# A change to a kernel

A Trainium2 kernel in Tile. Each change is traced through the code before it is run; then its result is given, and at the end why.

## The inputs

From the reference program:

~~~python
kernel_name = 'mk_prb_d1_jaxref_r4_4aa810'
~~~

The reference program's inputs, by name, type and shape:

~~~text
L0_attn_hidden_states: float32 [4, 1024, 512]
L0_attn_Wq: float32 [512, 2048]
L0_attn_bq: float32 [2048]
L0_attn_Wcmp: float32 [512, 1]
L0_attn_bcmp: float32 [1]
L0_attn_Wk: float32 [512, 128]
L0_attn_bk: float32 [128]
L0_attn_Wv: float32 [512, 128]
L0_attn_bv: float32 [128]
L0_attn_Wlk: float32 [512, 2048]
L0_attn_blk: float32 [2048]
L0_attn_Wlv: float32 [512, 2048]
L0_attn_blv: float32 [2048]
L0_attn_qn_w: float32 [128]
L0_attn_kn_w: float32 [128]
L0_attn_Wo: float32 [2048, 512]
L0_attn_bo: float32 [512]
L0_ffn_input2: float32 [512, 512]
L0_ffn_scale: float32 []
L0_ffn_scale1: float32 []
~~~

## The kernel

This version passes the check below.

~~~python
import math
from contextlib import ExitStack
import numpy as np
import concourse.bass as bass
import concourse.tile as tile
from concourse import mybir
from concourse.bass import ds, ts
from concourse.masks import make_identity
from concourse._compat import with_exitstack
F32 = mybir.dt.float32
BF16 = mybir.dt.bfloat16
U32 = mybir.dt.uint32
AF = mybir.ActivationFunctionType
ALU = mybir.AluOpType
AX = mybir.AxisListType
P = 128
D = 128
RATIO = 4
ROPE = 64
HALF = ROPE // 2
BLK = 32
NB = P // BLK
EPS_LN = 1e-5
EPS_RMS = 1e-6
NEG = -1e30
TAKEN = 3e38
TAKEN_FROM = 1e38
FP8_MIN_NORMAL = 2.0**-6
FP8_OVERFLOW = 1.1 * 2.0**119
@with_exitstack
def kernel_body(
    ctx: ExitStack,
    tc: tile.TileContext,
    hidden: bass.AP,
    Wq: bass.AP,
    bq: bass.AP,
    Wcmp: bass.AP,
    bcmp: bass.AP,
    Wk: bass.AP,
    bk: bass.AP,
    Wv: bass.AP,
    bv: bass.AP,
    Wlk: bass.AP,
    blk: bass.AP,
    Wlv: bass.AP,
    blv: bass.AP,
    qn_w: bass.AP,
    kn_w: bass.AP,
    Wo: bass.AP,
    bo: bass.AP,
    input2: bass.AP,
    scale: bass.AP,
    scale1: bass.AP,
    rope: bass.AP,
    rows: bass.AP,
    out: bass.AP,
):
    nc = tc.nc
    B, S, HID = hidden.shape
    NH = Wq.shape[1] // D
    KK = HID // P
    NCH = S // P
    NU = NH // 2
    NE = P // RATIO
    NT = B * NCH
    NN = NT * NU
    assert S // RATIO <= 2 * P and NU == 8 and HID == 512
    const = ctx.enter_context(tc.tile_pool(name="const", bufs=1))
    work = ctx.enter_context(tc.tile_pool(name="work", bufs=2))
    dram = ctx.enter_context(tc.tile_pool(name="dram", bufs=2, space=bass.MemoryType.DRAM))
    psum = ctx.enter_context(tc.tile_pool(name="psum", bufs=2, space=bass.MemoryType.PSUM))
    def blocks(v):
        return v.rearrange("p (b i) -> p b i", i=BLK)
    def scratch(name, shape=(P, 512), dtype=F32):
        return work.tile(list(shape), dtype, tag="scratch", name=name, bufs=3)
    def pp(name):
        return psum.tile([P, 512], F32, tag="pp", name=name, bufs=2)
    ctx.enter_context(tc.manual_schedule())
    x_tiles, angles = {}, {}
    def load_x(t, purpose):
        b, c = divmod(t, NCH)
        xt = work.tile([P, HID], F32, tag="x", name=f"x_{purpose}_{t}")
        nc.sync.dma_start(xt, hidden[b, ts(c, P), :])
        x_tiles[purpose, t] = xt
    def load_angles(t):
        c = t % NCH
        cs = work.tile([P, ROPE], F32, tag="cs", name=f"cs_{t}")
        nc.sync.dma_start(cs, rope[ts(c, P), :])
        cse = work.tile([NE, ROPE], F32, tag="cse", name=f"cse_{t}")
        nc.sync.dma_start(
            cse, rope.rearrange("(n r) f -> n r f", r=RATIO)[ts(c, NE), RATIO - 1, :]
        )
        angles[t] = (cs, cse)
    wqk_sb = [const.tile([P, KK, 512], F32, name=f"wqk_{u}") for u in range(NU)]
    wlv_sb = [const.tile([P, KK, 256], F32, name=f"wlv_{u}") for u in range(NU)]
    wo_sb = [const.tile([P, 2, HID], F32, name=f"wo_{u}") for u in range(NU)]
    def load_wqk(u, engine):
        for i, w in enumerate((Wq, Wlk)):
            engine.dma_start(
                wqk_sb[u][:, :, ts(i, 256)], w[:, ts(u, 256)].rearrange("(k p) n -> p k n", p=P)
            )
    def load_wlv(u, engine):
        engine.dma_start(wlv_sb[u], Wlv[:, ts(u, 256)].rearrange("(k p) n -> p k n", p=P))
    def load_wo(u, engine):
        engine.dma_start(wo_sb[u], Wo[ts(u, 256), :].rearrange("(h p) n -> p h n", p=P))
    load_x(0, "norm")
    load_wqk(0, nc.sync)
    load_x(1, "norm")
    load_angles(0)
    wkv_sb = const.tile([P, KK, 2 * D + 1], F32, name="wkv_sb")
    nc.sync.dma_start(wkv_sb[:, :, 0:D], Wk.rearrange("(k p) n -> p k n", p=P))
    nc.sync.dma_start(wkv_sb[:, :, D : 2 * D], Wv.rearrange("(k p) n -> p k n", p=P))
    load_wlv(0, nc.sync)
    load_wqk(1, nc.sync)
    load_angles(1)
    load_wlv(1, nc.sync)
    load_wqk(2, nc.sync)
    load_wlv(2, nc.sync)
    with nc.allow_non_contiguous_dma(reason="512 words once"):
        nc.scalar.dma_start(
            wkv_sb[:, :, 2 * D : 2 * D + 1], Wcmp.rearrange("(k p) o -> p k o", p=P)
        )
    bias_f = work.tile([P, 1024], F32, tag="probT", name="bias_f", bufs=1)[0:BLK, 0:512]
    nc.vector.memset(bias_f, 0.0)
    nc.scalar.dma_start(bias_f[0:NU, 0:256], bq.rearrange("(u n) -> u n", u=NU))
    nc.scalar.dma_start(bias_f[0:NU, 256:512], blk.rearrange("(u n) -> u n", u=NU))
    bkv_sb = const.tile([NE, 2 * D], F32, name="bkv_sb")
    nc.scalar.dma_start(bkv_sb[:, 0:D], bk.partition_broadcast(NE))
    nc.scalar.dma_start(bkv_sb[:, D : 2 * D], bv.partition_broadcast(NE))
    norm_w = const.tile([P, 2, D], F32, name="norm_w")
    nc.scalar.dma_start(norm_w[:, 0, :], qn_w.partition_broadcast(P))
    nc.scalar.dma_start(norm_w[:, 1, :], kn_w.partition_broadcast(P))
    blv_n = work.tile([P, 2, P], F32, tag="cT", name="blv_n", bufs=1)[0:NH, 0, :]
    nc.scalar.dma_start(blv_n, blv.rearrange("(h d) -> h d", h=NH))
    bcmp_sb = const.tile([P, 1], F32, name="bcmp_sb")
    nc.scalar.dma_start(bcmp_sb, bcmp.partition_broadcast(P))
    scales = const.tile([P, 2], F32, name="scales")
    nc.scalar.dma_start(scales[:, 0:1], scale.partition_broadcast(P))
    nc.scalar.dma_start(scales[:, 1:2], scale1.partition_broadcast(P))
    nhalf = const.tile([P, 4], F32, name="nhalf")
    nc.vector.memset(nhalf, -0.5)
    logits = const.tile([P, BLK], F32, name="logits")
    nc.vector.memset(logits, 0.0)
    picks = const.tile([P, NE], F32, name="picks")
    ident = const.tile([P, P], F32, name="ident")
    make_identity(nc, ident)
    ident_b = const.tile([P, P], BF16, name="ident_b")
    inv = const.tile([P, 1], F32, name="inv")
    bias_b = const.tile([P, 512], BF16, name="bias_b")
    nc.vector.memset(bias_b, 0.0)
    sel = const.tile([P, NU], BF16, name="sel")
    mask_b = const.tile([P, 2 * P + NE], BF16, name="mask_b")
    bo_sb = const.tile([P, HID], F32, name="bo_sb")
    blvT = const.tile([P, NH], F32, name="blvT")
    def small_constants():
        nc.vector.tensor_scalar(
            norm_w[:, 0, :], norm_w[:, 0, :], 1.0 / math.sqrt(D), None, ALU.mult
        )
        part = work.tile([P, 1024], F32, tag="probB", name="part", bufs=1).bitcast(BF16)
        part = part[0:BLK, 0:512]
        nc.vector.tensor_copy(bias_b[0:BLK, :], bias_f)
        nc.vector.tensor_tensor(bias_f, bias_f, bias_b[0:BLK, :], ALU.subtract)
        nc.vector.tensor_copy(part, bias_f)
        nc.vector.tensor_copy(bias_b[BLK : 2 * BLK, :], part)
        nc.vector.tensor_tensor(bias_f, bias_f, part, ALU.subtract)
        nc.vector.tensor_copy(bias_b[2 * BLK : 3 * BLK, :], bias_f)
        nc.vector.tensor_tensor(
            sel, ident[:, 0:NU], ident[:, BLK : BLK + NU], ALU.add
        )
        nc.vector.tensor_tensor(
            sel, sel, ident[:, 2 * BLK : 2 * BLK + NU], ALU.add
        )
    def pick_tokens():
        nc.gpsimd.memset(picks, 1.0)
        for base, step, mult in ((0, -RATIO, 1), (RATIO - 1, RATIO, -1)):
            nc.gpsimd.affine_select(
                out=picks,
                in_=picks,
                compare_op=ALU.is_ge,
                fill=0.0,
                base=base,
                pattern=[[step, NE]],
                channel_multiplier=mult,
            )
    def masks():
        mask_f = scratch("mask_f")
        nc.gpsimd.memset(mask_f[:, 0 : 2 * P + NE], 0.0)
        for cols, step, base, mult in (
            (ds(0, P), 1, 0, -1),
            (ds(P, P), -1, 0, 1),
            (ds(2 * P, NE), -RATIO, 1 - RATIO, 1),
        ):
            n = NE if step == -RATIO else P
            nc.gpsimd.affine_select(
                out=mask_f[:, cols],
                in_=mask_f[:, cols],
                compare_op=ALU.is_ge,
                fill=NEG,
                base=base,
                pattern=[[step, n]],
                channel_multiplier=mult,
            )
        nc.vector.tensor_copy(mask_b, mask_f[:, 0 : 2 * P + NE])
    def late_constants():
        nc.scalar.dma_start(bo_sb, bo.partition_broadcast(P))
        nc.vector.tensor_tensor(inv, scales[:, 0:1], scales[:, 1:2], ALU.mult)
        nc.vector.reciprocal(inv, inv)
        bp = pp("blvT_ps")
        nc.tensor.transpose(bp[:, 0:NH], blv_n, ident[:NH, :NH])
        nc.scalar.activation(blvT, bp[:, 0:NH], AF.Copy, scale=0.5)
    def quantize(dst, src, scalar, tag):
        v = scratch(f"qv_{tag}") if tag[0] == "x" else src
        m = scratch(f"qm_{tag}")
        nc.vector.tensor_scalar(v, src, scalar, None, ALU.mult)
        nc.vector.tensor_scalar(
            m.bitcast(U32), v.bitcast(U32), 0x7F800000, None, ALU.bitwise_and
        )
        nc.vector.tensor_scalar(m, m, FP8_MIN_NORMAL, 1.5 * 2.0**20, ALU.max, ALU.mult)
        nc.gpsimd.tensor_tensor(v, v, m, ALU.add)
        yield
        nc.gpsimd.tensor_tensor(v, v, m, ALU.subtract)
        yield
        nc.gpsimd.tensor_scalar(m, v, FP8_OVERFLOW, 0.0, ALU.mult, ALU.mult)
        yield
        nc.gpsimd.tensor_tensor(dst, v, m, ALU.add)
        yield
    w2_sb = const.tile([P, KK, HID], BF16, name="w2_sb")
    w2_raw = [wo_sb[NU // 2 + k][:, 0, :] for k in range(KK)]
    def round_w2():
        for k in range(KK):
            yield from quantize(w2_sb[:, k, :], w2_raw[k], scales[:, 1:2], f"w2_{k}")
    def rstd_of(ss, n, mul, eps, name):
        r = work.tile([P, 4], F32, tag="rstd", name=name, bufs=4)
        r = r[: ss.shape[0], 0:n]
        nc.gpsimd.tensor_scalar(r, ss, mul, eps, ALU.mult, ALU.add)
        nc.gpsimd.tensor_tensor(r, r, nhalf[: ss.shape[0], 0:n], ALU.pow)
        return r
    def square_sum(acc, src, name):
        junk = work.tile([P, D], BF16, tag="junk", name=f"junk_{name}", bufs=1)
        nc.scalar.activation(junk[: src.shape[0]], src, AF.Square, accum_out=acc)
    def rotate(th, cs, nh, a, name):
        p = th.shape[0]
        a = a.rearrange("p (h t f) -> p h t f", h=nh, t=2)
        bb = work.tile([P, 4, 2, HALF], F32, tag="ropeb", name=f"rb_{name}", bufs=1)
        bb = bb[:p, 0:nh]
        x12 = th[:, :, 0:ROPE].rearrange("p h (t f) -> p h t f", t=2)
        def wide(v):
            return v.unsqueeze(1).unsqueeze(1).to_broadcast([p, nh, 2, HALF])
        nc.gpsimd.tensor_tensor(bb, x12, wide(cs[:, HALF:ROPE]), ALU.mult)
        nc.vector.tensor_tensor(a, x12, wide(cs[:, 0:HALF]), ALU.mult)
        nc.vector.tensor_tensor(x12[:, :, 0, :], a[:, :, 0, :], bb[:, :, 1, :], ALU.subtract)
        nc.vector.tensor_tensor(x12[:, :, 1, :], a[:, :, 1, :], bb[:, :, 0, :], ALU.add)
    entries = {}
    chunks = {}
    def chunk_prep(t):
        b, c = divmod(t, NCH)
        xt = x_tiles.pop(("norm", t))
        if c == 0:
            entries[b] = (
                work.tile([P, 2 * P], F32, tag="ckT", name=f"ckT_{b}"),
                work.tile([P, 2, D], F32, tag="cv", name=f"cv_{b}"),
            )
        ckT, cv = entries[b]
        st = work.tile([P, 8], F32, tag="lnst", name=f"lnst_{t}")
        nc.vector.bn_stats(st[:, 0:6], xt)
        nc.vector.bn_aggr(st[:, 6:8], st[:, 0:6])
        r = rstd_of(st[:, 7:8], 1, 1.0, EPS_LN, f"lnr_{t}")
        yield "A0"
        if c == 0:
            nc.gpsimd.memset(cv, 0.0)
        yield "B0"
        xn = scratch(f"xn_{t}")
        nc.vector.tensor_scalar(xn, xt, st[:, 6:7], r, ALU.subtract, ALU.mult)
        yield "A1"
        yield "B1"
        xp = pp(f"xp_{t}")
        for k in range(KK):
            nc.tensor.transpose(xp[:, ts(k, P)], xn[:, ts(k, P)], ident)
        yield "A2"
        xnT = work.tile([P, KK, P], F32, tag="xnT", name=f"xnT_{t}")
        nc.scalar.copy(xnT.rearrange("p k s -> p (k s)"), xp)
        chunks[t] = xnT
        yield "B2"
        yp = pp(f"yp_{t}")
        for k in range(KK):
            nc.tensor.matmul(
                yp[:, 0 : 2 * D + 1],
                xnT[:, k, :],
                wkv_sb[:, k, :],
                start=(k == 0),
                stop=(k == KK - 1),
            )
        yield "A3"
        y = scratch(f"y_{t}")[:, 0 : 2 * D + 1]
        nc.scalar.copy(y[:, 0 : 2 * D], yp[:, 0 : 2 * D])
        nc.gpsimd.memset(y[:, 2 * D : 2 * D + 1], 1.0)
        nc.vector.tensor_scalar(
            logits[:, 0:1], yp[:, 2 * D : 2 * D + 1], bcmp_sb, None, ALU.add
        )
        row = work.tile([P, 2, BLK], F32, tag="row", name=f"row_{t}", bufs=1)
        red = work.tile([P, BLK // RATIO], F32, tag="red", name=f"red_{t}", bufs=1)
        nc.vector.transpose(row[:, 0, :], logits)
        fours = row[:, 0, :].rearrange("p (n r) -> p n r", r=RATIO)
        nc.vector.tensor_reduce(red, fours, AX.X, ALU.max)
        nc.vector.tensor_tensor(
            fours, fours, red.unsqueeze(2).to_broadcast([P, BLK // RATIO, RATIO]), ALU.subtract
        )
        nc.scalar.activation(row[:, 0, :], row[:, 0, :], AF.Exp)
        yield "B3"
        yield "A4"
        spread_w = work.tile([P, NE], F32, tag="spread", name=f"spread_{t}", bufs=1)
        nc.vector.transpose(row[:, 1, :], row[:, 0, :])
        nc.vector.tensor_scalar(spread_w, picks, row[:, 1, 0:1], None, ALU.mult)
        yield "B4"
        ep = pp(f"ep_{t}")
        nc.tensor.matmul(ep[0:NE, 0 : 2 * D + 1], spread_w, y, start=True, stop=True)
        yield "A5"
        total = work.tile([NE, 1], F32, tag="total", name=f"total_{t}", bufs=1)
        kv = work.tile([NE, 2, D], F32, tag="kv", name=f"kv_{t}", bufs=1)
        nc.vector.reciprocal(total, ep[0:NE, 2 * D : 2 * D + 1])
        nc.vector.scalar_tensor_tensor(
            kv.rearrange("p h d -> p (h d)"),
            ep[0:NE, 0 : 2 * D],
            total,
            bkv_sb,
            ALU.mult,
            ALU.add,
        )
        yield "B5"
        g, o = divmod(c * NE, P)
        nc.scalar.copy(cv[o : o + NE, g, :], kv[:, 1, :])
        ess = work.tile([NE, 1], F32, tag="ess", name=f"ess_{t}", bufs=1)
        square_sum(ess, kv[:, 0, :], f"e{t}")
        er = rstd_of(ess, 1, 1.0 / D, EPS_RMS, f"er_{t}")
        ck = kv[:, 0:1, :]
        yield "A6"
        yield "B6"
        nc.vector.scalar_tensor_tensor(
            ck[:, 0, :], ck[:, 0, :], er, norm_w[0:NE, 1, :], ALU.mult, ALU.mult
        )
        ra = work.tile([NE, ROPE], F32, tag="ra_e", name=f"ra_e{t}", bufs=1)
        rotate(ck, angles[t][1], 1, ra, f"e{t}")
        yield "A7"
        yield "B7"
        cp = pp(f"cp_{t}")
        nc.tensor.transpose(cp[:, 0:NE], ck[:, 0, :], ident[:NE, :NE])
        yield "A8"
        nc.vector.tensor_copy(ckT[:, ts(c, NE)], cp[:, 0:NE])
        yield "B8"
    def chunk_eight(t):
        xt, xnT = x_tiles["sum", t], chunks[t]
        x8 = work.tile([P, KK * P], BF16, tag="x8", name=f"x8_{t}", bufs=1)
        src = xnT.rearrange("p k s -> p (k s)")
        yield from quantize(x8, src, scales[:, 0:1], f"x_{t}")
        fp = pp(f"fp_{t}")
        for k in range(KK):
            nc.tensor.matmul(
                fp, x8[:, ts(k, P)], w2_sb[:, k, :], start=(k == 0), stop=(k == KK - 1)
            )
        yield
        f = scratch(f"f_{t}")
        nc.vector.scalar_tensor_tensor(f, fp, inv, bo_sb, ALU.mult, ALU.add)
        nc.gpsimd.tensor_tensor(xt, xt, f, ALU.add)
    units = {}
    def place(n):
        return divmod(n, NU)
    def queries(n):
        t, u = place(n)
        xnT = chunks[t]
        qp = psum.tile([P, 512], F32, tag="qp", name=f"qp_{n}")
        for k in range(KK):
            nc.tensor.matmul(qp, xnT[:, k, :], wqk_sb[u][:, k, :], start=(k == 0), stop=False)
        nc.tensor.matmul(
            qp, sel[:, u : u + 1].to_broadcast([P, P]), bias_b, start=False, stop=True
        )
        ss = work.tile([P, 4], F32, tag="ss", name=f"ss_{n}")
        units[n] = {"qp": qp, "ss": ss}
    def squares(n, heads):
        w = units[n]
        for i in heads:
            square_sum(w["ss"][:, i : i + 1], w["qp"][:, ts(i, D)], f"{n}_{i}")
    def spread(n):
        w = units[n]
        w["r"] = rstd_of(w["ss"], 4, 1.0 / D, EPS_RMS, f"r_{n}")
    def normalize(n):
        t, u = place(n)
        w = units[n]
        qp, r = w.pop("qp"), w["r"]
        th = work.tile([P, 4, D], F32, tag="th", name=f"th_{n}", bufs=1)
        for i in range(4):
            nc.vector.scalar_tensor_tensor(
                th[:, i, :],
                qp[:, ts(i, D)],
                r[:, i : i + 1],
                norm_w[:, i // 2, :],
                ALU.mult,
                ALU.mult,
            )
        thb = work.tile([P, NB, 2, 2 * BLK], F32, tag="thb", name=f"thb_{n}", bufs=1)
        spare = thb.rearrange("p b t x -> p (b t x)")[:, 0 : 4 * ROPE]
        rotate(th, angles[t][0], 4, spare, f"{n}")
        w["th"], w["thb"] = th, thb
    def by_dma(n):
        return NU <= n < NN - 1
    def turn_keys_here(n):
        w = units[n]
        th = w.pop("th")
        w.pop("thb")
        w["tq"] = tq = pp(f"tq_{n}")
        for i in range(4):
            nc.tensor.transpose(tq[:, ts(i, P)], th[:, i, :], ident)
    def keep_keys(n):
        w = units[n]
        tq = w.pop("tq").rearrange("p (t g a i) -> p t g a i", t=2, g=2, a=NB)
        qT, lkT = key_tiles(n)
        nc.scalar.copy(qT.rearrange("p a (i g) -> p g a i", g=2), tq[:, 0])
        nc.vector.tensor_copy(lkT.rearrange("p a (g i) -> p g a i", g=2), tq[:, 1])
    def key_tiles(n):
        w = units[n]
        qT = work.tile([P, NB, 2 * BLK], F32, tag="qT", name=f"qT_{n}")
        lkT = work.tile([P, NB, 2 * BLK], F32, tag="lkT", name=f"lkT_{n}", bufs=NU + 2)
        w["qT"], w["lkT"] = qT.rearrange("p a (i g) -> p (a i) g", g=2), lkT
        return qT, lkT
    def turn_keys(n):
        w = units[n]
        th = w.pop("th").rearrange("p g (b i) -> p b g i", i=BLK)
        thb = w.pop("thb")
        nc.vector.transpose(
            thb[:, :, 0, :].rearrange("p b (i g) -> p b g i", g=2), th[:, :, 0:2, :]
        )
        nc.vector.transpose(
            thb[:, :, 1, :].rearrange("p b (g i) -> p b g i", g=2), th[:, :, 2:4, :]
        )
        turned = dram.tile([NB, NB, BLK, 4 * BLK], F32, tag="qk", name=f"qk_{n}")
        for a in range(NB):
            nc.sync.dma_start(
                turned[a].rearrange("b j x -> j b x"),
                thb[ds(a * BLK, BLK)].rearrange("p b t x -> p b (t x)"),
            )
        w["turned"] = turned
    def fetch_keys(n):
        w = units[n]
        turned = w.pop("turned").rearrange("a b j (t x) -> t (b j) a x", t=2)
        for tile_, of in zip(key_tiles(n), (0, 1)):
            nc.sync.dma_start(tile_, turned[of])
    def values_of(n):
        t, u = place(n)
        xnT = chunks[t]
        vp = pp(f"vp_{n}")
        for k in range(KK):
            nc.tensor.matmul(
                vp[:, 0:256],
                xnT[:, k, :],
                wlv_sb[u][:, k, :],
                start=(k == 0),
                stop=(k == KK - 1),
            )
        units[n]["vp"] = vp
    def keep_values(n):
        w = units[n]
        lv = work.tile([P, 2, D], F32, tag="lv", name=f"lv_{n}", bufs=NU + 2)
        nc.scalar.copy(lv.rearrange("p h d -> p (h d)"), w.pop("vp")[:, 0:256])
        w["lv"] = lv
    heads = {}
    probs = [work.tile([P, 512], F32, name=f"prob_{h}", bufs=1) for h in range(2)]
    def columns(n):
        t, _ = place(n)
        c = t % NCH
        lo = 0 if c else P
        m = (c + 1) * NE
        return c, m, ds(lo, 2 * P - lo), ds(2 * P, m)
    def scores(n, h):
        t, _ = place(n)
        c, m, loc, spa = columns(n)
        w = units[n]
        qT, lkT = w["qT"], w["lkT"]
        ckT, _ = entries[t // NCH]
        sc = psum.tile([P, 512], F32, tag="sc", name=f"sc_{n}_{h}")
        q = qT[:, :, h]
        if c:
            nc.tensor.matmul(
                blocks(sc[:, 0:P]),
                q,
                units[n - NU]["lkT"][:, :, ds(h * BLK, BLK)],
                start=True,
                stop=True,
            )
        nc.tensor.matmul(
            blocks(sc[:, P : 2 * P]), q, lkT[:, :, ds(h * BLK, BLK)], start=True, stop=True
        )
        nc.tensor.matmul(sc[:, spa], q, ckT[:, 0:m], start=True, stop=False)
        nc.tensor.matmul(
            sc[:, ds(2 * P + m - NE, NE)],
            ident_b,
            mask_b[:, 2 * P : 2 * P + NE],
            start=False,
            stop=True,
        )
        heads[n, h] = {"sc": sc}
    def weigh(n, h):
        c, m, loc, spa = columns(n)
        w = heads[n, h]
        sc = w.pop("sc")
        top = work.tile([P, 8], F32, tag="top", name=f"top_{n}_{h}")
        neg = work.tile([P, 2], F32, tag="neg", name=f"neg_{n}_{h}")
        tot = work.tile([P, 2], F32, tag="tot", name=f"tot_{n}_{h}", bufs=3)
        taken = work.tile([P, 2 * P], BF16, tag="taken", name=f"taken_{n}_{h}")
        prob = probs[h]
        if n % (NU * NCH) == 0:
            nc.gpsimd.memset(prob[:, 2 * P + NE : 4 * P], 0.0)
        nc.vector.tensor_tensor_reduce(
            sc[:, loc], sc[:, loc], mask_b[:, loc], -1.0, TAKEN, ALU.add, ALU.min, neg[:, 0:1]
        )
        nc.vector.max(top, sc[:, spa])
        nc.vector.tensor_scalar(neg[:, 1:2], top[:, 0:1], -1.0, 1e29, ALU.mult, ALU.min)
        nc.vector.match_replace(taken[:, 0:m], top, sc[:, spa], TAKEN)
        nc.scalar.activation(
            prob[:, loc],
            sc[:, loc],
            AF.Exp,
            bias=neg[:, 0:1],
            scale=-1.0,
            accum_out=tot[:, 0:1],
        )
        nc.scalar.activation(prob[:, spa], sc[:, spa], AF.Exp, bias=neg[:, 1:2])
        w.update(tot=tot, taken=taken, prob=prob)
    def settle(n, h):
        c, m, loc, spa = columns(n)
        w = heads[n, h]
        tot, taken, prob = w["tot"], w["taken"], w["prob"]
        nc.vector.scalar_tensor_tensor(
            prob[:, spa],
            taken[:, 0:m],
            TAKEN_FROM,
            prob[:, spa],
            ALU.is_ge,
            ALU.mult,
            accum_out=tot[:, 1:2],
        )
        nc.vector.tensor_scalar(tot, tot, 1e-9, None, ALU.max)
        nc.vector.reciprocal(tot, tot)
        nc.vector.tensor_scalar(prob[:, spa], prob[:, spa], tot[:, 1:2], None, ALU.mult)
    def settle_window(n, h):
        _, _, loc, _ = columns(n)
        prob, tot = heads[n, h]["prob"], heads[n, h]["tot"]
        nc.scalar.mul(prob[:, loc], prob[:, loc], tot[:, 0:1])
    def parts_of(n):
        c, m, _, _ = columns(n)
        return range(0 if c else 1, 3 if m <= P else 4)
    def of_heads(tile_, n):
        g = 2 * len(parts_of(n))
        return tile_[:, 0 : NB * g * BLK].rearrange("p (b g i) -> p b g i", g=g, i=BLK)
    def turn(n):
        parts = parts_of(n)
        g = len(parts)
        pb = work.tile([P, 1024], F32, tag="probB", name=f"probB_{n}", bufs=1)
        pb = of_heads(pb, n)
        for h in range(2):
            prob = heads.pop((n, h))["prob"]
            nc.vector.transpose(
                pb[:, :, ds(h * g, g), :],
                prob[:, parts[0] * P : (parts[-1] + 1) * P].rearrange(
                    "p (g b i) -> p b g i", b=NB, i=BLK
                ),
            )
        turned = dram.tile([P, 1024], F32, tag="pr", name=f"pr_{n}")
        turned = turned[:, 0 : NB * 2 * g * BLK]
        nc.sync.dma_start(turned, pb.rearrange("p b g i -> p (b g i)"))
        units[n]["pr"] = turned
    def turn_here(n):
        w, parts = units[n], parts_of(n)
        g = len(parts)
        w["tp"] = []
        for h in range(2):
            prob = heads.pop((n, h))["prob"]
            if h and g == 2:
                tp = tp[:, g * P :]
            else:
                tp = pp(f"tp_{n}_{h}")
            for i in range(g):
                nc.tensor.transpose(tp[:, ts(i, P)], prob[:, ts(parts[i], P)], ident)
            w["tp"].append(tp[:, 0 : g * P])
    def keep_turned(n):
        w, g = units[n], len(parts_of(n))
        probT = work.tile([P, 1024], F32, tag="probT", name=f"probT_{n}", bufs=1)
        probT = of_heads(probT, n)
        for h, tp in enumerate(w.pop("tp")):
            (nc.vector.tensor_copy if h else nc.scalar.copy)(
                probT[:, :, ds(h * g, g), :],
                tp.rearrange("p (g a i) -> p a g i", a=NB, i=BLK),
            )
        w["probT"] = probT
    def fetch(n):
        probT = work.tile([P, 1024], F32, tag="probT", name=f"probT_{n}", bufs=1)
        probT = of_heads(probT, n)
        turned = units[n].pop("pr").rearrange("(a j) (b x) -> b j a x", a=NB, b=NB)
        for b in range(NB):
            nc.sync.dma_start(
                probT[ds(b * BLK, BLK)].rearrange("j a g i -> j a (g i)"), turned[b]
            )
        units[n]["probT"] = probT
    def values(n):
        t, _ = place(n)
        _, cv = entries[t // NCH]
        w, parts = units[n], parts_of(n)
        cp = psum.tile([P, 2, P], F32, tag="ctx", name=f"cp_{n}", bufs=1)
        probT = w.pop("probT")
        for h in range(2):
            for i in parts:
                if i < 2:
                    v = (w if i else units[n - NU])["lv"][:, h, :]
                else:
                    v = cv[:, i - 2, :]
                nc.tensor.matmul(
                    blocks(cp[:, h, :]),
                    v,
                    probT[:, :, h * len(parts) + i - parts[0], :],
                    start=(i == parts[0]),
                    stop=(i == parts[-1]),
                )
        w["cp"] = cp
    def keep_context(n):
        _, u = place(n)
        w = units[n]
        cT = work.tile([P, 2, P], F32, tag="cT", name=f"cT_{n}", bufs=1)
        cp = w.pop("cp")
        for h in range(2):
            nc.scalar.activation(
                cT[:, h, :],
                cp[:, h, :],
                AF.Identity,
                bias=blvT[:, 2 * u + h : 2 * u + h + 1],
                scale=0.5,
            )
        w["cT"] = cT
    outs = {}
    def to_output(n):
        t, u = place(n)
        b, c = divmod(t, NCH)
        if u == 0:
            outs[t] = psum.tile([P, HID], F32, tag="out", name=f"op_{t}", bufs=1)
        op, cT = outs[t], units[n].pop("cT")
        for h in range(2):
            nc.tensor.matmul(
                op,
                cT[:, h, :],
                wo_sb[u][:, h, :],
                start=(u == 0 and h == 0),
                stop=(u == NU - 1 and h == 1),
            )
        if u == NU - 1:
            xt = x_tiles.pop(("sum", t))
            nc.vector.tensor_tensor(xt, xt, op, ALU.add)
            nc.sync.dma_start(out[b, ts(c, P), :], xt)
    running = []
    def steps(n=1):
        for g in running:
            for _ in range(n):
                next(g, None)
    def until(g, step):
        for at in g:
            if at == step:
                break
    def for_unit(n, *todo):
        if 0 <= n < NN:
            for f, *more in todo:
                f(n, *more)
    first, rounding = chunk_prep(0), round_w2()
    until(first, "A1")
    nc.vector.tensor_copy(ident_b, ident)
    until(first, "B2")
    small_constants()
    pick_tokens()
    masks()
    for s in range(-2, NN + 2):
        t, u = place(s)
        if s == -2 or u == 7 and 0 <= t and t + 2 < NT:
            running = [*running[-2:], chunk_prep(t + 2)]
        if u == 3 and 0 <= t < NT:
            load_x(t, "sum")
            running = [*running[-2:], chunk_eight(t)]
        if u == 4 and 0 <= t and t + 2 < NT:
            load_x(t + 2, "norm")
        for_unit(s, (scores, 0), (scores, 1))
        for_unit(s - 2, (keep_context,))
        for_unit(s, (weigh, 0), (weigh, 1))
        for_unit(s + 2, (queries,))
        if not by_dma(s + 1) and s < NU:
            for_unit(s + 1, (turn_keys_here,))
        for_unit(s, (settle, 0), (settle, 1))
        if s < 0:
            until(first, "B4" if s == -2 else "B6")
        steps()
        for_unit(s + 2, (squares, (0, 1, 2, 3)), (spread,))
        if not by_dma(s + 1) and s < NU:
            for_unit(s + 1, (keep_keys,))
        for_unit(s, (settle_window, 0), (settle_window, 1))
        for_unit(s - 2, (to_output,))
        steps()
        if by_dma(s):
            turn(s)
        if s == -1:
            until(first, "B7")
        for_unit(s + 1, (values_of,))
        if s == -1:
            until(first, "B8")
        if not by_dma(s):
            for_unit(s, (turn_here,))
        for_unit(s + 2, (normalize,))
        for_unit(s - 1, (values,))
        if by_dma(s):
            fetch(s)
        else:
            for_unit(s, (keep_turned,))
        if s + 2 >= NU:
            for_unit(s + 2, (turn_keys,), (fetch_keys,))
        for_unit(s + 1, (keep_values,))
        if s < NU:
            if s == -1:
                late_constants()
                for k in range(KK):
                    nc.scalar.dma_start(w2_raw[k], input2[ts(k, P), :])
            if 0 <= s < KK:
                for _ in range(4):
                    next(rounding, None)
            if 3 <= s + 5 < NU:
                load_wqk(s + 5, nc.scalar)
            if 3 <= s + 4 < NU:
                load_wlv(s + 4, nc.scalar)
            if 0 <= s + 1 < NU:
                load_wo(s + 1, nc.scalar)
        if u == 6 and 0 <= t and t + 2 < NT:
            load_angles(t + 2)
        units.pop(s - 1 - NU, None)
_INS = [
    "L0_attn_hidden_states", "L0_attn_Wq", "L0_attn_bq", "L0_attn_Wcmp", "L0_attn_bcmp",
    "L0_attn_Wk", "L0_attn_bk", "L0_attn_Wv", "L0_attn_bv", "L0_attn_Wlk", "L0_attn_blk",
    "L0_attn_Wlv", "L0_attn_blv", "L0_attn_qn_w", "L0_attn_kn_w", "L0_attn_Wo", "L0_attn_bo",
    "L0_ffn_input2", "L0_ffn_scale", "L0_ffn_scale1",
]
_OUTS = [((4, 1024, 512), "float32")]
def _constants(seq):
    freq = np.float32(1.0) / np.float32(10000.0) ** (
        np.arange(HALF, dtype=np.float32) * np.float32(2.0 / ROPE)
    )
    ang = np.arange(seq, dtype=np.float32)[:, None] * freq[None, :]
    rope = np.concatenate([np.cos(ang), np.sin(ang)], axis=1).astype(np.float32)
    r = np.arange(P) % 32
    rows = [(r // 3 == s) for s in range(3)] + [(r % 3 == k) for k in range(3)]
    return {"rope": rope, "rows": np.stack(rows, axis=1).astype(np.float32)}
def kernel(**inputs):
    import concourse.bacc as _bacc
    from concourse.bass_utils import run_bass_kernel_spmd as _run
    nc = _bacc.Bacc("TRN2", target_bir_lowering=False, num_devices=1)
    given = {name: np.ascontiguousarray(inputs[name]).reshape(np.shape(inputs[name]) or (1,)) for name in _INS}
    given.update(_constants(given[_INS[0]].shape[1]))
    arrays, args = {}, []
    for name, a in given.items():
        arrays[f"in_{name}_dram"] = a
        args.append(
            nc.dram_tensor(
                f"in_{name}_dram", a.shape, mybir.dt.from_np(a.dtype), kind="ExternalInput"
            ).ap()
        )
    for i, (shape, dtype) in enumerate(_OUTS):
        dt = mybir.dt.from_np(np.dtype(dtype))
        args.append(nc.dram_tensor(f"out_{i}_dram", shape, dt, kind="ExternalOutput").ap())
    with tile.TileContext(nc) as tc:
        kernel_body(tc, *args)
    r = _run(nc, [arrays], core_ids=[0])
    return r.results[0]["out_0_dram"]
~~~

## The check

Each version is built for the chip and then run in the instruction-level simulator with its race detector on. The run must end, and the outputs must be finite and agree with the reference within bounds. A version can fail by a data race, a semaphore race, a deadlock, NaN or inf, wrong values, a read of memory that it has not written, or a refusal by the build. The simulator fills memory that was never written with NaN and refuses most reads of bytes that still belong to an earlier tile. Tile gives a tile its slot at its first write; tiles of one tag take their slots in the order in which the code first writes them, while other ready work may be reordered; a deadlock over slots is found when the kernel is built.

## Change 1, to the kernel above

~~~diff
--- before.py
+++ after.py
@@ -120,18 +120,17 @@
         nc.scalar.dma_start(
             wkv_sb[:, :, 2 * D : 2 * D + 1], Wcmp.rearrange("(k p) o -> p k o", p=P)
         )
-    bias_f = work.tile([P, 1024], F32, tag="probT", name="bias_f", bufs=1)[0:BLK, 0:512]
+    bias_f = work.tile([P, 1024], F32, tag="probT", name="bias_f", bufs=1)[0:BLK, 0:768]
     nc.vector.memset(bias_f, 0.0)
     nc.scalar.dma_start(bias_f[0:NU, 0:256], bq.rearrange("(u n) -> u n", u=NU))
     nc.scalar.dma_start(bias_f[0:NU, 256:512], blk.rearrange("(u n) -> u n", u=NU))
+    nc.scalar.dma_start(bias_f[0:NU, 512:768], blv.rearrange("(u n) -> u n", u=NU))
     bkv_sb = const.tile([NE, 2 * D], F32, name="bkv_sb")
     nc.scalar.dma_start(bkv_sb[:, 0:D], bk.partition_broadcast(NE))
     nc.scalar.dma_start(bkv_sb[:, D : 2 * D], bv.partition_broadcast(NE))
     norm_w = const.tile([P, 2, D], F32, name="norm_w")
     nc.scalar.dma_start(norm_w[:, 0, :], qn_w.partition_broadcast(P))
     nc.scalar.dma_start(norm_w[:, 1, :], kn_w.partition_broadcast(P))
-    blv_n = work.tile([P, 2, P], F32, tag="cT", name="blv_n", bufs=1)[0:NH, 0, :]
-    nc.scalar.dma_start(blv_n, blv.rearrange("(h d) -> h d", h=NH))
     bcmp_sb = const.tile([P, 1], F32, name="bcmp_sb")
     nc.scalar.dma_start(bcmp_sb, bcmp.partition_broadcast(P))
     scales = const.tile([P, 2], F32, name="scales")
@@ -146,18 +145,17 @@
     make_identity(nc, ident)
     ident_b = const.tile([P, P], BF16, name="ident_b")
     inv = const.tile([P, 1], F32, name="inv")
-    bias_b = const.tile([P, 512], BF16, name="bias_b")
+    bias_b = const.tile([P, 768], BF16, name="bias_b")
     nc.vector.memset(bias_b, 0.0)
     sel = const.tile([P, NU], BF16, name="sel")
     mask_b = const.tile([P, 2 * P + NE], BF16, name="mask_b")
     bo_sb = const.tile([P, HID], F32, name="bo_sb")
-    blvT = const.tile([P, NH], F32, name="blvT")
     def small_constants():
         nc.vector.tensor_scalar(
             norm_w[:, 0, :], norm_w[:, 0, :], 1.0 / math.sqrt(D), None, ALU.mult
         )
         part = work.tile([P, 1024], F32, tag="probB", name="part", bufs=1).bitcast(BF16)
-        part = part[0:BLK, 0:512]
+        part = part[0:BLK, 0:768]
         nc.vector.tensor_copy(bias_b[0:BLK, :], bias_f)
         nc.vector.tensor_tensor(bias_f, bias_f, bias_b[0:BLK, :], ALU.subtract)
         nc.vector.tensor_copy(part, bias_f)
@@ -205,12 +203,30 @@
         nc.scalar.dma_start(bo_sb, bo.partition_broadcast(P))
         nc.vector.tensor_tensor(inv, scales[:, 0:1], scales[:, 1:2], ALU.mult)
         nc.vector.reciprocal(inv, inv)
-        bp = pp("blvT_ps")
-        nc.tensor.transpose(bp[:, 0:NH], blv_n, ident[:NH, :NH])
-        nc.scalar.activation(blvT, bp[:, 0:NH], AF.Copy, scale=0.5)
-    def quantize(dst, src, scalar, tag):
+    less = dram.tile([NU, 768], F32, name="less", bufs=1)
+    def first_rows():
+        row = work.tile([P, 1024], F32, tag="probT", name="first_rows", bufs=1)[0:NU, 0:768]
+        for i, w in enumerate((Wq, Wlk, Wlv)):
+            nc.sync.dma_start(row[:, ts(i, 256)], w[0].rearrange("(u n) -> u n", u=NU))
+        nc.gpsimd.tensor_scalar(row, row, -1.0, None, ALU.mult)
+        nc.gpsimd.dma_start(less, row)
+    def fold_biases(u):
+        for w, cols, biases in (
+            (wqk_sb[u], ds(0, 512), ((bq, 0), (blk, 256))),
+            (wlv_sb[u], ds(512, 256), ((blv, 0),)),
+        ):
+            n = w.shape[2]
+            nc.gpsimd.dma_start(
+                w,
+                less[u, cols].partition_broadcast(P).unsqueeze(1).to_broadcast([P, KK, n]),
+                accum_op=ALU.add,
+            )
+            for bias, at in biases:
+                nc.gpsimd.dma_start(w[0:1, 0, ds(at, 256)], bias[ts(u, 256)].partition_broadcast(1))
+    def quantize(dst, src, scalar, tag, m=None):
         v = scratch(f"qv_{tag}") if tag[0] == "x" else src
-        m = scratch(f"qm_{tag}")
+        if m is None:
+            m = scratch(f"qm_{tag}")
         nc.vector.tensor_scalar(v, src, scalar, None, ALU.mult)
         nc.vector.tensor_scalar(
             m.bitcast(U32), v.bitcast(U32), 0x7F800000, None, ALU.bitwise_and
@@ -228,7 +244,8 @@
     w2_raw = [wo_sb[NU // 2 + k][:, 0, :] for k in range(KK)]
     def round_w2():
         for k in range(KK):
-            yield from quantize(w2_sb[:, k, :], w2_raw[k], scales[:, 1:2], f"w2_{k}")
+            spare = wo_sb[NU // 2 + k][:, 1, :]
+            yield from quantize(w2_sb[:, k, :], w2_raw[k], scales[:, 1:2], f"w2_{k}", spare)
     def rstd_of(ss, n, mul, eps, name):
         r = work.tile([P, 4], F32, tag="rstd", name=name, bufs=4)
         r = r[: ss.shape[0], 0:n]
@@ -270,7 +287,10 @@
             nc.gpsimd.memset(cv, 0.0)
         yield "B0"
         xn = scratch(f"xn_{t}")
-        nc.vector.tensor_scalar(xn, xt, st[:, 6:7], r, ALU.subtract, ALU.mult)
+        off = work.tile([P, 1], F32, tag="off", name=f"off_{t}")
+        nc.vector.tensor_scalar(xn, xt, st[:, 6:7], 0.0, ALU.subtract, ALU.add, accum_out=off)
+        nc.vector.tensor_scalar(off, off, 1.0 / HID, None, ALU.mult)
+        nc.vector.tensor_scalar(xn, xn, off, r, ALU.subtract, ALU.mult)
         yield "A1"
         yield "B1"
         xp = pp(f"xp_{t}")
@@ -307,13 +327,21 @@
         )
         nc.scalar.activation(row[:, 0, :], row[:, 0, :], AF.Exp)
         yield "B3"
+        if t:
+            eights[t], step = begin_eight(t)
+            next(step)
+            nc.vector.memset(xnT[0:1, 0, :], 1.0)
         yield "A4"
         spread_w = work.tile([P, NE], F32, tag="spread", name=f"spread_{t}", bufs=1)
         nc.vector.transpose(row[:, 1, :], row[:, 0, :])
         nc.vector.tensor_scalar(spread_w, picks, row[:, 1, 0:1], None, ALU.mult)
+        if t:
+            next(step, None)
         yield "B4"
         ep = pp(f"ep_{t}")
         nc.tensor.matmul(ep[0:NE, 0 : 2 * D + 1], spread_w, y, start=True, stop=True)
+        if t:
+            next(step, None)
         yield "A5"
         total = work.tile([NE, 1], F32, tag="total", name=f"total_{t}", bufs=1)
         kv = work.tile([NE, 2, D], F32, tag="kv", name=f"kv_{t}", bufs=1)
@@ -326,6 +354,8 @@
             ALU.mult,
             ALU.add,
         )
+        if t:
+            next(step, None)
         yield "B5"
         g, o = divmod(c * NE, P)
         nc.scalar.copy(cv[o : o + NE, g, :], kv[:, 1, :])
@@ -347,32 +377,47 @@
         yield "A8"
         nc.vector.tensor_copy(ckT[:, ts(c, NE)], cp[:, 0:NE])
         yield "B8"
+    eights = {}
+    def begin_eight(t):
+        x8 = work.tile([P, KK * P], BF16, tag="x8", name=f"x8_{t}")
+        src = chunks[t].rearrange("p k s -> p (k s)")
+        return x8, quantize(x8, src, scales[:, 0:1], f"x_{t}")
     def chunk_eight(t):
-        xt, xnT = x_tiles["sum", t], chunks[t]
-        x8 = work.tile([P, KK * P], BF16, tag="x8", name=f"x8_{t}", bufs=1)
-        src = xnT.rearrange("p k s -> p (k s)")
-        yield from quantize(x8, src, scales[:, 0:1], f"x_{t}")
+        if not t:
+            eights[t], step = begin_eight(t)
+            yield from step
+        x8 = eights.pop(t)
         fp = pp(f"fp_{t}")
         for k in range(KK):
             nc.tensor.matmul(
                 fp, x8[:, ts(k, P)], w2_sb[:, k, :], start=(k == 0), stop=(k == KK - 1)
             )
         yield
+        xt = x_tiles["sum", t]
         f = scratch(f"f_{t}")
         nc.vector.scalar_tensor_tensor(f, fp, inv, bo_sb, ALU.mult, ALU.add)
         nc.gpsimd.tensor_tensor(xt, xt, f, ALU.add)
     units = {}
     def place(n):
         return divmod(n, NU)
+    def add_biases(out_, u, cols):
+        nc.tensor.matmul(
+            out_, sel[:, u : u + 1].to_broadcast([P, P]), bias_b[:, cols], start=False, stop=True
+        )
     def queries(n):
         t, u = place(n)
         xnT = chunks[t]
         qp = psum.tile([P, 512], F32, tag="qp", name=f"qp_{n}")
         for k in range(KK):
-            nc.tensor.matmul(qp, xnT[:, k, :], wqk_sb[u][:, k, :], start=(k == 0), stop=False)
-        nc.tensor.matmul(
-            qp, sel[:, u : u + 1].to_broadcast([P, P]), bias_b, start=False, stop=True
-        )
+            nc.tensor.matmul(
+                qp,
+                xnT[:, k, :],
+                wqk_sb[u][:, k, :],
+                start=(k == 0),
+                stop=(t > 0 and k == KK - 1),
+            )
+        if not t:
+            add_biases(qp, u, ds(0, 512))
         ss = work.tile([P, 4], F32, tag="ss", name=f"ss_{n}")
         units[n] = {"qp": qp, "ss": ss}
     def squares(n, heads):
@@ -453,8 +498,10 @@
                 xnT[:, k, :],
                 wlv_sb[u][:, k, :],
                 start=(k == 0),
-                stop=(k == KK - 1),
-            )
+                stop=(t > 0 and k == KK - 1),
+            )
+        if not t:
+            add_biases(vp[:, 0:256], u, ds(512, 256))
         units[n]["vp"] = vp
     def keep_values(n):
         w = units[n]
@@ -620,18 +667,9 @@
                 )
         w["cp"] = cp
     def keep_context(n):
-        _, u = place(n)
         w = units[n]
         cT = work.tile([P, 2, P], F32, tag="cT", name=f"cT_{n}", bufs=1)
-        cp = w.pop("cp")
-        for h in range(2):
-            nc.scalar.activation(
-                cT[:, h, :],
-                cp[:, h, :],
-                AF.Identity,
-                bias=blvT[:, 2 * u + h : 2 * u + h + 1],
-                scale=0.5,
-            )
+        nc.scalar.activation(cT, w.pop("cp"), AF.Copy, scale=0.5)
         w["cT"] = cT
     outs = {}
     def to_output(n):
@@ -678,6 +716,7 @@
             running = [*running[-2:], chunk_prep(t + 2)]
         if u == 3 and 0 <= t < NT:
             load_x(t, "sum")
+        if u == (5 if t else 4) and 0 <= t < NT:
             running = [*running[-2:], chunk_eight(t)]
         if u == 4 and 0 <= t and t + 2 < NT:
             load_x(t + 2, "norm")
@@ -715,11 +754,17 @@
         if s + 2 >= NU:
             for_unit(s + 2, (turn_keys,), (fetch_keys,))
         for_unit(s + 1, (keep_values,))
+        if s == NU:
+            fold_biases(NU - 1)
         if s < NU:
             if s == -1:
                 late_constants()
                 for k in range(KK):
                     nc.scalar.dma_start(w2_raw[k], input2[ts(k, P), :])
+            if s == -1:
+                first_rows()
+            if 1 <= s:
+                fold_biases(s - 1)
             if 0 <= s < KK:
                 for _ in range(4):
                     next(rounding, None)
~~~

### Trace

1. The diff in order.
- `bias_f` (tag `probT`) and `part` (tag `probB`) widen from 512 to 768 columns. `blv` goes into `bias_f[0:NU, 512:768]`. `blv_n` (tag `cT`) goes.
- `bias_b` becomes [P, 768] BF16. `blvT` and its `pp` transpose go.
- New DRAM tile `less` [8, 768]. `first_rows` uses tag `probT`. `fold_biases(u)` does accumulating and plain gpsimd DMAs into `wqk_sb[u]` and `wlv_sb[u]`.
- `quantize` takes an optional `m`. `round_w2` passes `wo_sb[4+k][:, 1, :]`.
- `xn` gets a second centering through tile `off`.
- `chunk_prep` for t > 0 quantizes early, then sets `xnT[0:1, 0, :]` to 1. `x8` goes to two buffers.
- `chunk_eight` starts at u = 4 for t = 0 and at u = 5 afterwards.
- `queries` and `values_of` add biases by matmul only at t = 0. `keep_context` becomes one Copy with scale 0.5.
- `fold_biases` is called at s = 1..7 for u = s-1, and at s = 8 for u = 7.

2. Does the algebra hold? The folded weight is W_k − W_0 for every hidden row, and row 0 is then replaced by the bias. With sum_k xn_k = 0, sum xn_k (W_k − W_0) equals sum xn_k W_k. The k = 0 term is zero, so x_0 may become 1 and carry the bias. Hidden row 0 is p = 0, k = 0 under "(k p) n", which matches both `w[0:1, 0, ...]` and `xnT[0:1, 0, :]`. The zero sum is what `off` secures: `accum_out=off` with op1 add and 0.0 gives the row sum, then `1.0 / HID`, then the subtraction. The residue is at fp32 rounding level. Holds.

3. `blv` formerly entered as 0.5·blv on the context. It now sits in `lv`, multiplied by local probabilities that `settle_window` normalizes to sum 1, then by 0.5. `cv` carries no blv in either version. At c > 0 the previous chunk's `lv` carries it too. Equal.

4. Columns: `first_rows` puts Wq at 0, Wlk at 256 and Wlv at 512. `fold_biases` takes `ds(0, 512)` for `wqk_sb` (n = 512) and `ds(512, 256)` for `wlv_sb` (n = 256). The broadcast source is [P, KK, n]. `bias_b[:, ds(512, 256)]` goes to `vp[:, 0:256]`, inside one bank. `part` has 2048 BF16 columns available. Shapes agree.

5. Is any weight folded too early or too late? `queries(u)` runs at s = u−2, `values_of(u)` at s = u−1, and the fold at s = u+1. The folded use is `queries(8+u)` at s = u+6 and `values_of(8+u)` at u+7. For u = 7: last raw read s = 6, fold s = 8, first folded read s = 13. `less` is written at s = −1. Closed on both sides.

6. Accumulate followed by a plain write into row 0: the Trainium skill's DMA page says two DMAs through one engine are not ordered and that the completion semaphore must be waited on. Both writes go through tracked tile `w`, so the write-after-write dependency gets its semaphore. Accumulate is issued from gpsimd, the required engine. No destination element repeats; the repeated source is allowed.

7. `xnT` timing. For t = 1, `chunk_prep` reaches A_k at s = k−2. The yp matmuls precede A3 (s = 1). At s = 2, `next(step)` copies xnT·scale into scratch `v`, and the memset follows. `queries(8)` is at s = 6. For t = 2 the start is s = 7, the memset s = 11, the queries s = 14. The last t = 31 has the same spacing. `xnT_0` stays raw, and `chunk_eight(0)` reads it at s = 4. `xnT_2` is written at s = 9, after `values_of(7)` at s = 6. Good.

8. Scratch (3 slots): at s = 2, `y_1`, `qv_1` and `qm_1` are live. Would a fourth come? `round_w2` no longer takes scratch. `y_1` ends with the ep matmul, and the quantize pair ends before B5 (s = 3). `qv_0` comes at s = 4. For t = 2 the pair ends at s = 12 and `f_1` comes at s = 13. Never four.

9. `spare`: rounding of k runs at s = k, and `load_wo(4+k)` at s = 3+k; for k = 3 that is s = 3 against 6. The spare half is written by the bitwise op before any read.

10. `x8`: `x8_1` is written at s = 3 and read at s = 13. `x8_0` is written at 5 and read at 6. `x8_2` is written at 12, using the slot freed by `x8_0`. `x8_3` is written at 20, after s = 13. A pool of free slots serves this order.

11. Tag `pp` (2 slots) at s = 6. `turn_keys_here(7)` takes `tq_7`. The first `steps()` then takes `cp_1` (A8) and, on the fifth next of `chunk_eight(0)`, `fp_0`. That makes three in code order, since `keep_keys(7)` comes after. Is it a cycle? `fp_0` waits on TensorE for `tq_7`'s release. The releasing copies on ScalarE and VectorE depend on `tq_7` only. Before them stand `squares(8)`, reading `qp_8`, whose matmuls are issued earlier, and vector work independent of `fp_0`. No TensorE instruction behind `fp_0` is needed, and other ready work may go first. A stall, not a cycle. At t ≥ 1, u = 5, `chunk_prep` is at A6/B6 with no `pp`.

12. Tag `probT`: `bias_f` ends in `small_constants`, `first_rows` ends with its DMA at s = −1, and `probT_0` comes at s = 0. Ordered.

13. The sum trigger `xt = x_tiles["sum", t]` is read at s = 8t+5 or later and popped by `to_output` at s = 8t+9. `running` keeps three entries, and `chunk_prep(2)` finishes at s = 15, while still listed.

14. Space in bytes per partition.
- Const: wqk 65536, wlv 32768, wo 32768, wkv 4128, bkv and norm_w 2048, logits, picks, ident and ident_b 1024, bias_b 1536, mask 576, bo 2048, w2 4096, small ones 160. Sum 146688.
- Work: scratch 6144, x 4096, cs and cse 1024, probT and probB 8192, cT 1024, rstd 128, junk 256, ropeb 1024, ckT and cv 4096, lnst 64, xnT 4096, row, red, spread, total and ess 480, kv 1024, ra_e 256, x8 2048, ss 64, th and thb 4096, qT 2048, lkT and lv 20480, prob 4096, top, neg and tot 224, taken 1024, off 64. Sum 66048.
- Total 212736 against about 208 KiB. It fits, with a thin margin, and the page gives the limit only approximately.

15. Operands: the Copy activation from PSUM to SBUF F32 with an immediate scale is legal. No gpsimd compute touches PSUM; `row` and `spare` are in SBUF.

16. Weighing: no certain fault appears. Residual risks are the thin SBUF margin and the three-tile `pp` moment at s = 6. The riskiest new access is the ones row in `xnT`, closed by `next(step)` standing before the memset, and by the folds at s = u+1 lying between raw and folded reads. The forecast is a pass.

Verdict before the run: it passes the check (chance of passing: 77 in 100).

### Result

The version passed the check.

## Why change 1 passed

A near version deadlocked:

~~~text
DeadlockException: Deadlock detected!
Tile vp_4_807 (needed by I-808, InstMatmult from kernel.py::494) is waiting for a slot of tag 'pp' of pool 'psum' (bufs=2); all of that tag's slots are held by ep_1_772, tq_4_759.
Tile qm_x_0_777 (needed by I-779, InstTensorScalarPtr from kernel.py::230) is waiting for a slot of tag 'scratch' of pool 'work' (bufs=3); all of that tag's slots are held by qm_x_1_641, qv_x_0_776, qv_x_1_640.
If the tiles on a line above must be live at the same time, raise bufs= for their tag or give some of them another tag.
  line 811, in kernel: with tile.TileContext(nc) as tc:
~~~

From that version to this one:

~~~diff
--- before.py
+++ after.py
@@ -224,7 +224,8 @@
             for bias, at in biases:
                 nc.gpsimd.dma_start(w[0:1, 0, ds(at, 256)], bias[ts(u, 256)].partition_broadcast(1))
-    def quantize(dst, src, scalar, tag):
+    def quantize(dst, src, scalar, tag, m=None):
         v = scratch(f"qv_{tag}") if tag[0] == "x" else src
-        m = scratch(f"qm_{tag}")
+        if m is None:
+            m = scratch(f"qm_{tag}")
         nc.vector.tensor_scalar(v, src, scalar, None, ALU.mult)
         nc.vector.tensor_scalar(
@@ -244,5 +245,6 @@
     def round_w2():
         for k in range(KK):
-            yield from quantize(w2_sb[:, k, :], w2_raw[k], scales[:, 1:2], f"w2_{k}")
+            spare = wo_sb[NU // 2 + k][:, 1, :]
+            yield from quantize(w2_sb[:, k, :], w2_raw[k], scales[:, 1:2], f"w2_{k}", spare)
     def rstd_of(ss, n, mul, eps, name):
         r = work.tile([P, 4], F32, tag="rstd", name=name, bufs=4)
@@ -715,5 +717,5 @@
         if u == 3 and 0 <= t < NT:
             load_x(t, "sum")
-        if u == (5 if t else 3) and 0 <= t < NT:
+        if u == (5 if t else 4) and 0 <= t < NT:
             running = [*running[-2:], chunk_eight(t)]
         if u == 4 and 0 <= t and t + 2 < NT:
~~~

The tightest place is tag `scratch`, with three slots. `chunk_prep(1)` takes `y_1`, `qv_x_1` and `qm_x_1` by s = 2. Its last quantize add is traced only in the second `steps()` of s = 3. The line that keeps this right is `if u == (5 if t else 4)`: `chunk_eight(0)` asks for its pair at s = 4.

The near version had `5 if t else 3`. In the first `steps()` of s = 3, `qv_x_0` could take the third slot (left by `y_1` after the ep matmul, and used in that version by `qm_w2_2`, which `round_w2` asks for at the end of s = 2), but `qm_x_0` found `qm_x_1`, `qv_x_0` and `qv_x_1` holding all three, as the message prints. Likely the cycle closes on GpSimd: the `v, v, m` add for x_0 stands before the last add for x_1, which frees the pair. VectorE stops at I-779, so the later reads of `ep_1` and `tq_4` do not run, and `vp_4` gets no `pp` slot.

The deciding rule, that a tile waits for a slot of its tag, comes from the message. Engine order under `manual_schedule` is inferred from which tiles were held. Passing `spare` as `m` also takes `round_w2` out of `scratch`. Whether the later start alone would suffice is not run.

On a chip. No chip run of this version is shown, and a pass in the simulator leaves that open.

The trace in hindsight. Step 8 decided it: the x_1 pair ends at s = 3 and `qv_0` comes at s = 4, so there are never four live scratch tiles. The recount agrees, and the near version's message shows the four-tile case one unit earlier. Step 14 recounts to 146688 + 66048 = 212736 bytes, below the limit of about 208 KiB; the build accepted it. The three-tile `pp` moment of step 11 (`tq_7`, `cp_1`, `fp_0`) is settled as no deadlock. Its "other ready work may go first" was a guess, and the held `tq_4` speaks against relying on it; its other reason, that no TensorE instruction behind `fp_0` is needed, carries the step.

To carry over. When a change moves work into an interleaved generator, list the live tiles of each shared tag at every step, and check that some holder can be released without any instruction that waits for the newcomer or stands behind one that does, on any engine.
